# Gated squared attention, gated convolutional recurrence and top-2 mixture of experts

A Trainium2 kernel in raw Bass, and a series of changes to it. Each change is traced through the code, then its result is given.

The kernel normalises tokens, projects them, and walks 16 groups of four heads in a software-pipelined loop of five steps per group, then runs expert jobs of 128 rows each. In the heads loop the Tensor engine makes scores and gate exponents in PSUM, the Vector engine takes magnitudes, the Scalar engine squares and exponentiates, and the Pool engine multiplies the diagonal blocks. The sums return to the Tensor engine, and the normalisation and routing for the expert jobs are threaded into the loop at the steps that `IN_HEADS` names. The SP queue moves split queries, keys and gate rows through DRAM into two alternating slots. The printed orders between engines are hand-written semaphore waits on running counts.

## The inputs

The reference program's inputs, by name, type and shape:

~~~text
L0_attn_a_x: float32 [4, 512, 128]
L0_attn_a_W: float32 [400, 128]
L0_attn_b_Wi: float32 [128, 128]
L0_attn_b_Wf: float32 [128, 128]
L0_attn_b_Wg: float32 [128, 128]
L0_attn_b_conv_i: float32 [128, 4]
L0_attn_b_conv_f: float32 [128, 4]
L0_attn_b_g_norm_weight: float32 [128]
L0_attn_b_Wo: float32 [128, 128]
L0_ffn_gate_w: float32 [8, 128]
L0_ffn_expert_bias: float32 [8]
L0_ffn_w1: float32 [8, 128, 352]
L0_ffn_w2: float32 [8, 352, 128]
L0_ffn_w3: float32 [8, 128, 352]
~~~

## The kernel

This version passes the check below. Parts that the changes do not touch are left out, as marked.

~~~python
from contextlib import ExitStack
import concourse.bass as bass
from concourse import mybir
F32 = mybir.dt.float32
BF16 = mybir.dt.bfloat16
I32 = mybir.dt.int32
U32 = mybir.dt.uint32
ALU = mybir.AluOpType
ACT = mybir.ActivationFunctionType
AX = mybir.AxisListType
ADD, SUB, MUL = ALU.add, ALU.subtract, ALU.mult
P = 128
B, T, C = 4, 512, 128
NT = B * T // P
TB = T // P
H, HS = 16, 8
VW = HS + 1
GH = 4
NG = H // GH
GROUPS = B * NG
NE, HID = 8, 352
HC = [(0, 128), (128, 128), (256, 96)]
HP = P * len(HC)
TOPK = 2
HT = NT // 2
JOBS = 23
ALL = 4 * JOBS
ROWS, OUTS = 12, 8
LN_EPS = 1e-5
LOG_EPS = 1e-7
CONV_K = 4
NEG = -1e30
OFF = [(i, j) for i in range(1, TB) for j in range(i)]
PAIR = {ij: n for n, ij in enumerate(OFF + [(j, j) for j in range(TB)])}
NOFF = len(OFF)
UNITS = 10
PAIRS = UNITS // 2
def unit_plan():
    plan = []
    for r in range(0, GH, 2):
        plan += [("diag", r), ("far", r), ("diag", r + 1), ("far", r + 1), ("mid", r)]
    return plan
PLAN = unit_plan()
def block_at(r, i, j):
    if i == j:
        return PLAN.index(("diag", r)), P * j
    if j == 1:
        return PLAN.index(("mid", r - r % 2)), 256 * (r % 2) + P * (i - 2)
    u = PLAN.index(("far", r))
    return (u, P * (i - 1)) if j == 0 else (u, 384)
def build(nc, x, W, Wi, Wf, Wg, conv_i, conv_f, gnw, Wo, gate_w, ebias, w1, w2, w3, out):
    x_rows = x.rearrange("b (t p) c -> p (b t) c", p=P)
    out_rows = out.rearrange("b (t p) c -> p (b t) c", p=P)
    xs_d = [nc.dram_tensor(f"scaled_rows{m}", [HT * TOPK * P, C], F32, kind="Internal").ap() for m in range(4)]
    parts_d = nc.dram_tensor("parts", [2, 2, H, 5, HS, T], BF16, kind="Internal").ap()
    gates_d = nc.dram_tensor("gates", [2, 2, H, 3, T], BF16, kind="Internal").ap()
    yr_d = [nc.dram_tensor(f"token_out{m}", [(HT * TOPK + JOBS) * P, C], F32, kind="Internal").ap() for m in range(4)]
    with ExitStack() as ctx:
        def sb(name, shape, dt=F32):
            return ctx.enter_context(nc.sbuf_tensor(name, shape, dt))
        def sem(name):
            return ctx.enter_context(nc.semaphore(name))
        ps = ctx.enter_context(nc.psum_tensor("ps", [P, 8, 512], F32))
# ... lines 64 to 81 left out
        WT = sb("WT", [P, 3 * C + H])
# ... lines 83 to 106 left out
        def link(ins, who="dve"):
            count[who] += 1
            engine, done = own[who]
            ins.then_inc(done, 1)
            engine.wait_ge(done, count[who])
        def bc(ap, shape):
            return ap.to_broadcast(shape)
        NORMS = [(1, 0), (1, 1), (1, 2), (1, 3), (2, 0), (2, 1), (3, 0), (3, 1), (2, 2), (2, 3), (3, 2), (3, 3)]
        def norm_number(n, b):
            return b if n == 0 else B + NORMS.index((n, b))
        def batch(b):
            return slice(TB * b, TB * b + TB)
# ... lines 119 to 128 left out
        def norm_root_half(hf):
            g = nc.gpsimd
            t = slice(HT * hf, HT * hf + HT)
            g.wait_ge(s_var, hf + 1)
            g.tensor_tensor(lnr[:, t], lnv[:, t], mhalf[:, :], ALU.pow).then_inc(s_std, 1)
        def norm_apply_half(hf):
            v = nc.vector
            v.wait_ge(s_std, hf + 1)
            for i in range(HT * hf, HT * hf + HT):
                v.tensor_scalar(xh[:, i, :], xt[:, i, :], mv[:, i, 0:1], lnr[:, i:i + 1], SUB, MUL).then_inc(s_norm, 1)
        def norm_stats(n, b):
            v = nc.vector
# ... lines 141 to 153 left out
        def norm_root(n, b):
            g = nc.gpsimd
            g.wait_ge(s_var, 2 + NORMS.index((n, b)) + 1)
            g.tensor_tensor(lnr[:, batch(b)], lnv[:, batch(b)], mhalf[:, 0:TB], ALU.pow).then_inc(s_std, 1)
        def norm_apply(n, b):
            v = nc.vector
            v.wait_ge(s_xTp, norm_number(n - 1, b) + 1)
            v.wait_ge(s_std, 2 + NORMS.index((n, b)) + 1)
            for i in range(TB * b, TB * b + TB):
                v.tensor_scalar(xh[:, i, :], xt[:, i, :], mv[:, i, 0:1], lnr[:, i:i + 1], SUB, MUL).then_inc(s_norm, 1)
        def turn_tensor(n, b, bank):
            pe = nc.tensor
            pe.wait_ge(s_norm, TB * (norm_number(n, b) + 1))
            for k in range(TB):
                ins = pe.transpose(ps[:, bank, P * k:P * k + P], xh[:, TB * b + k, :], ident[:, :])
            ins.then_inc(s_xTp, 1)
        def turn_scalar(n, b, bank):
            a = nc.scalar
            a.wait_ge(s_xTp, norm_number(n, b) + 1)
            stored = {1: hf_of(b), 2: 1 + hf_of(b), 3: 1 + hf_of(b)}.get(n, 0)
            if stored:
                a.wait_ge(s_xs, 32 * stored)
            a.activation(xT[:, 512 * b:512 * b + 512], ps[:, bank, :], ACT.Copy).then_inc(s_xT, 1)
        def hf_of(b):
            return b // 2
# ... lines 179 to 207 left out
        jobf = sb("jobf", [P, JOBS])
        job_expert = sb("job_expert", [P, 2, JOBS], I32)
        room = sb("room", [P, (2 * B + B) * T])
        qk = room[:, 0:2 * B * T].rearrange("p (n b t) -> p n b t", n=2, b=B)
        GT = room[0:H, 2 * B * T:3 * B * T].rearrange("p (b t) -> p b t", b=B)
        w13 = room[:, 0:NE * 2 * HID].rearrange("p (e m h) -> p e m h", e=NE, m=2)
        room2 = sb("room2", [P, 2 * 3 * T])
        part = room2[:, :].bitcast(BF16).rearrange("p (a n k t) -> p a n k t", a=2, n=2, k=3)
        rest = sb("rest", [P, 2, T])
        inlane = rest[:, :, :].rearrange("p n t -> p (n t)").bitcast(BF16).rearrange("p (r l) -> p r l", r=TOPK * HT)
        tiled = sb("tiled", [P, ROWS * C])
        rows = tiled[:, :].rearrange("p (n c) -> p n c", n=ROWS)
        def gate_keys(G, r):
            own, n = slice(96, 102), T // 2
            free = xh[own, (2 + G % 2) * TB:(3 + G % 2) * TB, :].rearrange("p i c -> p (i c)")
            other = (WT[own, 0:n], keys[own, :]) if G % 2 else (tiled[own, 8 * C:8 * C + n], tiled[own, 8 * C + n:12 * C])
            return (free[:, 0:n], free[:, n:2 * n], *other)[r].bitcast(BF16)
        gp = tiled[0:H, :].bitcast(BF16).rearrange("h (n k t) -> h n k t", n=2, k=3)
        w2s = room2[:, 0:NE * len(HC) * C].rearrange("p (e k c) -> p e k c", e=NE, k=len(HC))
        att = ctx.enter_context(ExitStack())
        def asb(name, shape, dt=F32):
            return att.enter_context(nc.sbuf_tensor(name, shape, dt))
        keys = asb("keys", [P, T // 2])
        QS = asb("QS", [102, 2, 8, T], BF16)
        KS = asb("KS", [102, 2, 8, T], BF16)
        PP = asb("PP", [P, 2, UNITS, 512])
        mx = asb("mx", [P, B, 2])
        mxa = asb("mxa", [P, B, 2])
        fs = asb("fs", [P, B])
        feps = asb("feps", [P, B])
        va = asb("va", [P, NT, H, VW])
        z = asb("z", [P, NT, H])
        az = asb("az", [P, NT, H])
        lg = asb("lg", [P, NT, H])
        Gt = asb("Gt", [P, B, TB, H])
        Ct = asb("Ct", [P, B, TB, H])
        dec = asb("dec", [P, B, NOFF, H])
        rowf = asb("rowf", [P, B, TB, H])
        gr = rest[0:H, 0, :]
        vp = asb("vp", [P, 2, NOFF, H, VW])
        A = asb("A", [P, 3, 1024])
# ... lines 249 to 251 left out
        E = asb("E", [P, 4, 512])
        OT = asb("OT", [P, 7, P])
        tmp = asb("tmp", [P, 3, GH, VW])
        YS = asb("YS", [P, TB, H, VW])
# ... lines 256 to 293 left out
        BK_S, BK_D, BK_OFF, BK_DIA, BK_T = 0, 4, 5, 6, 7
        NCONST = 17
        PARTS, GPARTS = 9, 5
        STACKS = 16 * 7
        STORES = 16 * 10
        def proj_sync():
            sp = nc.sync
            for b in range(B):
                sp.dma_start(xt[:, TB * b:TB * b + TB, :], x_rows[:, TB * b:TB * b + TB, :]).then_inc(s_x, 16)
            sp.dma_start(Wrows[:, :, :], W[0:3 * C, :].rearrange("(n p) c -> p n c", p=P)).then_inc(s_w, 16)
            sp.dma_start(Wgr[:, :], W[3 * C:3 * C + H, :]).then_inc(s_w, 16)
            sp.dma_start(gwr[:, :], gate_w).then_inc(s_w, 16)
            sp.dma_start(ebt[:, :], ebias.partition_broadcast(P)).then_inc(s_eb, 16)
        def fill_sync():
            sp = nc.sync
            sp.wait_ge(s_const, 4)
            for t in (QS, KS):
                rows96 = t[72:96].rearrange("p s h t -> p (s h t)").bitcast(F32).rearrange("p (n c) -> p n c", c=C)
                sp.dma_start(rows96, bc(zeros[0:24, :].unsqueeze(1), [24, rows96.shape[1], C])).then_inc(s_fill, 16)
            wide = KS[96:102].rearrange("p s h t -> p (s h t)").bitcast(F32).rearrange("p (n c) -> p n c", c=C)
            sp.dma_start(wide, bc(zeros[0:6, :].unsqueeze(1), [6, wide.shape[1], C])).then_inc(s_fill, 16)
            gates = QS[96:102].rearrange("p s h (n c) -> p (s h n) c", c=P)
            sp.dma_start(gates, bc(onesb[0:6, :].unsqueeze(1), [6, gates.shape[1], P])).then_inc(s_fill, 16)
        def keys_sync(G):
            sp, b = nc.sync, G // NG
            if G < 2:
                sp.wait_ge(s_vzp, 3 + G)
                for r in range(GH):
                    gates = gate_keys(G, r)[0:3].rearrange("p (n c) -> p n c", c=P)
                    sp.dma_start(gates, bc(onesb[0:3, :].unsqueeze(1), [3, gates.shape[1], P])).then_inc(s_keys[G], 16)
            else:
                sp.wait_ge(s_D, GH * (G - 1))
            for r in range(GH):
                sp.dma_start(gate_keys(G, r)[3:6], gates_d[b % 2, 1, GH * (G % NG) + r]).then_inc(s_keys[G % 2], 16)
        def stack_sync(n):
            sp, b, half, slot = nc.sync, n // 2, n % 2, n % 2
            if half == 0:
                sp.wait_ge(s_part, PARTS * (b + 1))
                if b >= 2:
                    sp.wait_ge(s_stack[0], STACKS * (b - 1))
                    sp.wait_ge(s_stack[1], STACKS * (b - 1))
                for which, pieces in ((0, 3), (1, 5)):
                    for k in range(pieces):
                        sp.dma_start(parts_d[b % 2, which, :, k, :, :], part[:, b % 2, which, k % 3, :]).then_inc(s_store, 16)
                sp.wait_ge(s_gpart, GPARTS * (b + 1))
                for n2 in range(2):
                    sp.dma_start(gates_d[b % 2, n2], gp[:, n2, :, :]).then_inc(s_store, 16)
                sp.wait_ge(s_store, STORES * (b + 1))
            if n >= 2:
                sp.wait_ge(s_S, PAIRS * 2 * (n - 1))
                sp.wait_ge(s_D, 8 * (n - 1))
            heads = slice(8 * half, 8 * half + 8)
            for k in range(3):
                sp.dma_start(QS[24 * k:24 * k + 24, slot, :, :],
                             parts_d[b % 2, 0, heads, 0:3, :, :].rearrange("h k d t -> (k d) h t")).then_inc(s_stack[slot], 16)
                sp.dma_start(KS[24 * k:24 * k + 24, slot, :, :],
                             parts_d[b % 2, 1, heads, k:k + 3, :, :].rearrange("h k d t -> (k d) h t")).then_inc(s_stack[slot], 16)
            sp.dma_start(QS[96:99, slot, :, :], gates_d[b % 2, 0, heads].rearrange("h k t -> k h t")).then_inc(s_stack[slot], 16)
            keys_sync(2 * n)
            keys_sync(2 * n + 1)
        def const_pool():
            g = nc.gpsimd
            def part1(t, v):
                link(g.memset(t[:], v), who="pool")
            def triangle(t, op, fill, base, pattern, cm):
                g.affine_select(out=t[:], in_=t[:], compare_op=op, fill=fill, base=base,
                                pattern=pattern, channel_multiplier=cm).then_inc(s_const, 1)
# ... lines 361 to 364 left out
            g.memset(zeros[:, :], 0.0).then_inc(s_const, 1)
            g.memset(onesb[:, :], 1.0).then_inc(s_const, 1)
            g.memset(ones[:, :], 1.0).then_inc(s_const, 1)
            g.memset(va[:, :, :, HS:VW], 1.0).then_inc(s_const, 1)
# ... lines 369 to 377 left out
            triangle(trib, ALU.is_ge, 0.0, -1, [[1, P]], -1)
            g.iota(iom8[:, :], [[1, NE]], base=-8, channel_multiplier=0, allow_small_or_imprecise_dtypes=True).then_inc(s_const, 1)
            g.iota(iojob[:, :], [[1, JOBS]], base=0, channel_multiplier=0, allow_small_or_imprecise_dtypes=True).then_inc(s_const, 1)
            g.iota(io128[:, :], [[P, HT]], base=0, channel_multiplier=0, allow_small_or_imprecise_dtypes=True).then_inc(s_const, 1)
            g.iota(iolane[:, :], [[1, P]], base=0, channel_multiplier=0, allow_small_or_imprecise_dtypes=True).then_inc(s_const, 1)
            g.iota(idhi[:, :], [[1, 1]], base=HT * TOPK, channel_multiplier=HT * TOPK, allow_small_or_imprecise_dtypes=True).then_inc(s_const, 1)
            g.iota(idpad[:, :], [[P, JOBS]], base=HT * TOPK * (P + 1), channel_multiplier=1, allow_small_or_imprecise_dtypes=True).then_inc(s_const, 1)
            g.iota(idlo[:, :, :], [[1, TOPK], [TOPK, HT]], base=0, channel_multiplier=0, allow_small_or_imprecise_dtypes=True).then_inc(s_const, 1)
            part1(carry1, 1.0)
            g.memset(carry1[:, :, 0:1], 0.0).then_inc(s_const, 1)
# ... lines 388 to 390 left out
        def bound_pool(hf):
            g = nc.gpsimd
            g.wait_ge(s_mx, 4 * (hf + 1))
            b2 = slice(2 * hf, 2 * hf + 2)
            g.partition_all_reduce(mxa[:, b2, :].rearrange("p b n -> p (b n)"), mx[:, b2, :].rearrange("p b n -> p (b n)"),
                                   P, bass.bass_isa.ReduceOp.max).then_inc(s_mxa, 1)
        def weights_tensor():
            pe = nc.tensor
            pe.wait_ge(s_const, 1)
            pe.wait_ge(s_w, 48)
            for n in range(3):
                pe.transpose(ps[:, 7, P * n:P * n + P], Wrows[:, n, :], ident[:, :])
            pe.transpose(ps[:, 7, 3 * P:3 * P + H], Wgr[:, :], ident[0:H, 0:H])
            pe.transpose(ps[:, 7, 3 * P + H:3 * P + H + NE], gwr[:, :], ident[0:NE, 0:NE]).then_inc(s_wT, 1)
        def proj_tensor(b):
# ... lines 406 to 412 left out
            for n in range(2):
                if b:
                    pe.wait_ge(s_qk, 2 * b - 1 + n)
                pe.matmul(ps[:, 2 + n, :], WT[:, C * n:C * n + C], xT[:, T * b:T * b + T],
                          start=True, stop=True).then_inc(s_qkp, 1)
            if b:
                pe.wait_ge(s_vz, 2 * b)
            for t in range(TB):
                i = TB * b + t
                ins = pe.matmul(ps[:, 4 + t // 2, 256 * (t % 2):256 * (t % 2) + C + H], xT[:, P * i:P * i + P],
                                WT[:, 2 * C:3 * C + H], start=True, stop=True)
            ins.then_inc(s_vzp, 1)
        def gates_tensor(hf):
            pe = nc.tensor
# ... lines 427 to 443 left out
        def proj_scalar(b):
            a = nc.scalar
            if b == 0:
                a.wait_ge(s_wT, 1)
                a.activation(WT[:, :], ps[:, 7, 0:3 * C + H], ACT.Copy).then_inc(s_wTc, 1)
                a.activation(gwT[:, :], ps[:, 7, 3 * C + H:3 * C + H + NE], ACT.Copy).then_inc(s_wTc, 1)
            turn_scalar(0, b, b % 2)
            for n in range(2):
                a.wait_ge(s_qkp, 2 * b + n + 1)
                a.activation(qk[:, n, b, :], ps[:, 2 + n, :], ACT.Copy).then_inc(s_qk, 1)
            a.wait_ge(s_vzp, b + 1)
            a.wait_ge(s_const, 6)
            for t in range(0, TB, 2):
# ... lines 457 to 461 left out
        def gates_scalar(hf):
            a = nc.scalar
            t = slice(HT * hf, HT * hf + HT)
            a.wait_ge(s_vz, 4 * (hf + 1))
            link(a.activation(az[:, t], z[:, t], ACT.Abs), who="act")
            link(a.activation(az[:, t], az[:, t], ACT.Exp, scale=-1.0), who="act")
            a.activation(az[:, t], az[:, t], ACT.Ln, bias=1.0).then_inc(s_l, 1)
        def decays_scalar(hf):
            a = nc.scalar
            b2 = slice(2 * hf, 2 * hf + 2)
            a.wait_ge(s_dif, hf + 1)
            a.activation(dec[:, b2], dec[:, b2], ACT.Exp).then_inc(s_exp, 1)
            a.activation(rowf[:, b2, 1:TB, :], rowf[:, b2, 1:TB, :], ACT.Exp).then_inc(s_exp, 1)
        def gates_vector(hf):
# ... lines 476 to 484 left out
            for i in range(2, TB):
                link(v.tensor_tensor(Ct[:, b2, i, :], Ct[:, b2, i - 1, :], whole[:, :, i - 1], ADD))
            v.tensor_tensor(Gt[:, b2, 1:TB, :], Ct[:, b2, 1:TB, :], own[:, :, 1:TB], ADD).then_inc(s_gt, 1)
            v.wait_ge(s_gt, hf + 1)
            n = 0
# ... lines 490 to 493 left out
        def gate_rows_vector(b):
            v = nc.vector
            v.wait_ge(s_gTp, b + 1)
            v.tensor_copy(GT[:, b, :], ps[0:H, 7, :]).then_inc(s_gT, 1)
        def bound_vector(hf):
            v = nc.vector
            for b in range(2 * hf, 2 * hf + 2):
                for n in range(2):
                    v.wait_ge(s_qk, 2 * b + n + 1)
                    v.tensor_reduce(mx[:, b, n:n + 1], qk[:, n, b, :], AX.X, ALU.max, apply_absolute_value=True).then_inc(s_mx, 1)
        def bound_scale_vector(hf):
            v = nc.vector
# ... lines 506 to 552 left out
                v.wait_ge(s_gpart, gdone + 4)
                v.tensor_scalar(gp[:, 1, :, :], gp[:, 0, :, :], -1.0, None, MUL).then_inc(s_gpart, 1)
        def decayed_pool(b, n):
            g = nc.gpsimd
            if n == 0:
                g.wait_ge(s_exp, 2 * (b // 2) + 2)
                g.wait_ge(s_vz, 2 * b + 2)
                if b >= 2:
                    g.wait_ge(s_pv, 2 * NG * (b - 1))
            j = OFF[n][1]
            g.tensor_tensor(vp[:, b % 2, n, :, :], va[:, TB * b + j, :, :],
                            bc(dec[:, b, n, :].unsqueeze(2), [P, H, VW]), MUL).then_inc(s_vp, 1)
        AT_OFF, AT_DIA = PAIRS + 3, PAIRS + 4
        AT_TAKE_OFF, AT_TAKE_DIA = PAIRS + 2, PAIRS + 3
        AT_TURN_OFF, AT_TURN_DIA = 2 * PAIRS + 1, 2 * PAIRS + 2
        LAST = PAIRS * (GROUPS + 1) + 4
        def at(U, offset, stage):
            G, n = divmod(U - offset, PAIRS)
            if 0 <= G < GROUPS and n == 0:
                stage(G)
        def heads_of(p):
            return [PLAN[u][1] for u in (2 * p, 2 * p + 1) if PLAN[u][0] == "diag"]
        def scores_tensor(G, p):
            pe = nc.tensor
            b, g = divmod(G, NG)
            n, half = 2 * b + g // 2, g % 2
            slot = n % 2
            U = PAIRS * G + p
            if p == 0 and half == 0:
                pe.wait_ge(s_stack[slot], STACKS * (b + 1))
            if p == 0:
                pe.wait_ge(s_keys[G % 2], 16 * GH * (G // 2 + 2))
            if U >= 2:
                pe.wait_ge(s_A, U - 1)
            for u in (2 * p, 2 * p + 1):
                kind, r = PLAN[u]
                bank = ps[:, BK_S + 2 * (U % 2) + u % 2, :]
                def block(col, width, r, j, t0):
                    h = 4 * half + r
                    return pe.matmul(bank[:, col:col + width], KS[:, slot, h, P * j:P * j + P],
                                     QS[:, slot, h, t0:t0 + width], start=True, stop=True)
                if kind == "diag":
                    for j in range(TB):
                        ins = block(P * j, P, r, j, P * j)
                elif kind == "far":
                    block(0, 384, r, 0, P)
                    ins = block(384, P, r, 2, 3 * P)
                else:
                    block(0, 256, r, 1, 2 * P)
                    ins = block(256, 256, r + 1, 1, 2 * P)
            ins.then_inc(s_S, 1)
            for r in heads_of(p):
                hh = GH * G + r
                if hh:
                    pe.wait_ge(s_E, hh)
                h = 4 * half + r
                dst = ps[:, BK_D, :]
                for j in range(TB):
                    pe.matmul(dst[:, P * j:P * j + P], gate_keys(G, r)[:, P * j:P * j + P], QS[96:102, slot, h, P * j:P * j + P],
                              start=(j == 0), stop=False, skip_group_check=True)
                pe.matmul(dst, identb[:, :], negmask[:, :, :].rearrange("p j t -> p (j t)"), start=False, stop=True,
                          skip_group_check=True).then_inc(s_D, 1)
        def off_sums_tensor(G):
            pe = nc.tensor
            b, g = divmod(G, NG)
            pe.wait_ge(s_vp, NOFF * (b + 1))
            pe.wait_ge(s_Q, PAIRS * (G + 1))
            if G:
                pe.wait_ge(s_Y, 2 * G - 1)
            for n, (i, j) in enumerate(OFF):
                for r in range(GH):
                    u, col = block_at(r, i, j)
                    ins = pe.matmul(ps[32 * r:32 * r + VW, BK_OFF, P * i:P * i + P], vp[:, b % 2, n, GH * g + r, :],
                                    PP[:, G % 2, u, col:col + P], start=(n == 0), stop=False, skip_group_check=True)
            ins.then_inc(s_pv, 1)
        def diagonal_sums_tensor(G):
            pe = nc.tensor
            b, g = divmod(G, NG)
            pe.wait_ge(s_PD, GH * (G + 1))
            if G:
                pe.wait_ge(s_Y, 2 * G)
            for j in range(TB):
                for r in range(GH):
                    u, col = block_at(r, j, j)
                    ins = pe.matmul(ps[32 * r:32 * r + VW, BK_DIA, P * j:P * j + P], va[:, TB * b + j, GH * g + r, :],
                                    PP[:, G % 2, u, col:col + P], start=(j == 0), stop=False, skip_group_check=True)
            ins.then_inc(s_pv, 1)
        def turn_sums_tensor(G, part2):
            pe = nc.tensor
            pe.wait_ge(s_Od if part2 else s_Oo, G + 1)
            bank = BK_DIA if part2 else BK_OFF
            for k in range(4) if part2 else range(3):
                ins = pe.transpose(ps[:, bank, P * k:P * k + P], OT[:, (3 if part2 else 0) + k, :], ident[:, :])
            ins.then_inc(s_OT, 1)
        def heads_tensor():
            pe = nc.tensor
            pe.wait_ge(s_gT, B)
            pe.wait_ge(s_vz, 2 * B)
            pe.wait_ge(s_zb, 2)
            pe.wait_ge(s_fill, 64)
            pe.wait_ge(s_const, 8)
            for U in range(LAST):
                if U < PAIRS * GROUPS:
                    scores_tensor(*divmod(U, PAIRS))
                at(U, AT_OFF, off_sums_tensor)
                at(U, AT_DIA, diagonal_sums_tensor)
                at(U, AT_TURN_OFF, lambda G: turn_sums_tensor(G, False))
                at(U, AT_TURN_DIA, lambda G: turn_sums_tensor(G, True))
                prepare_heads_tensor(U)
                if U in TAIL:
                    job_tensor(TAIL.index(U))
        def heads_vector():
            v = nc.vector
            v.wait_ge(s_vz, 2 * B)
            for k in (BK_OFF, BK_DIA):
                v.memset(ps[:, k, :], 0.0).then_inc(s_zb, 1)
            for U in range(LAST):
                if U < PAIRS * GROUPS:
                    v.wait_ge(s_S, U + 1)
                    if U >= 3:
                        v.wait_ge(s_Q, U - 2)
                    bank = BK_S + 2 * (U % 2)
                    v.tensor_scalar(A[:, U % 3, :].bitcast(I32), ps[:, bank:bank + 2, :].rearrange("p k t -> p (k t)").bitcast(I32),
# ... lines 676 to 684 left out
        def combine_vector(G, part2):
# ... lines 686 to 690 left out
            if not part2:
                v.tensor_tensor(tmp[:], turned[:, 0:3], bc(rowf[:, b, 1:TB, hs].unsqueeze(3), [P, 3, GH, VW]), MUL).then_inc(s_Y, 1)
                return
            v.wait_ge(s_Y, 2 * G + 1)
            link(v.tensor_copy(YS[:, 0, hs, :], turned[:, 0]))
            v.tensor_tensor(YS[:, 1:TB, hs, :], turned[:, 1:4], tmp[:], ADD).then_inc(s_Y, 1)
            v.wait_ge(s_Y, 2 * G + 2)
            if g == NG - 1:
                link(v.reciprocal(rn[:, :, :], YS[:, :, :, HS]))
# ... lines 700 to 703 left out
        def square_scalar(G, p):
            a = nc.scalar
            U = PAIRS * G + p
            a.wait_ge(s_A, U + 1)
            if G >= 2 and p == 0:
                a.wait_ge(s_pv, 2 * (G - 1))
            a.activation(PP[:, G % 2, 2 * p:2 * p + 2, :].rearrange("p k t -> p (k t)"), A[:, U % 3, :], ACT.Square,
                         bias=feps[:, G // NG:G // NG + 1]).then_inc(s_Q, 1)
        def gate_scalar(G, r):
            a = nc.scalar
            hh = GH * G + r
            a.wait_ge(s_D, hh + 1)
            if hh >= 4:
                a.wait_ge(s_PD, hh - 3)
            a.activation(E[:, hh % 4, :], ps[:, BK_D, :], ACT.Exp).then_inc(s_E, 1)
        def take_sums_scalar(G, diagonal):
            a = nc.scalar
            a.wait_ge(s_pv, 2 * G + 1 + diagonal)
            if G:
                a.wait_ge(s_OT, 2 * G - 1 + diagonal)
# ... lines 724 to 742 left out
        def heads_pool():
            g = nc.gpsimd
            for G in range(GROUPS):
                for r in range(GH):
                    u = PLAN.index(("diag", r))
                    hh = GH * G + r
                    g.wait_ge(s_E, hh + 1)
                    g.wait_ge(s_Q, PAIRS * G + u // 2 + 1)
                    w = PP[:, G % 2, u, :]
                    g.tensor_tensor(w, w, E[:, hh % 4, :], MUL).then_inc(s_PD, 1)
                    prepare_heads_pool(hh)
                    n = GH * (G % NG) + r - GH - 2
# ... lines 755 to 812 left out
        s_u = sem("s_u")
        s_rec = sem("s_rec")
        s_og = sem("s_og")
        s_sq = sem("s_sq")
        s_ho = sem("s_ho")
        s_ms = sem("s_ms")
        s_rt = sem("s_rt")
        s_xr = sem("s_xr")
        BK_A, BK_B, BK_R, BK_Y, BK_F, BK_I, BK_X = 0, 1, 3, 4, 5, 6, 7
        TAIL = [81, 83, 85, 87]
        IN_HEADS = {'stats0': 28, 'apply0': 32, 'turn0': 34, 'stats1': 48, 'apply1': 51, 'turn1': 53, 'logits': 54,
                    'softmax': 55, 'exp': 56, 'top': 57, 'first': 58, 'second': 59, 'ranks': 60, 'weigh': 60, 'scale0': 61,
                    'scale1': 62, 'slots': 61, 'spread': 62, 'high': 62, 'lanes0': 63, 'lanes1': 63, 'number': 64, 'ids': 65, 'experts': 66, 'stats2': 68, 'apply2': 77, 'turn2': 79}
        ROOTS_IN_HEADS = {24: 0, 40: 1, 56: 2}
        IN_FIRST = {'stats': 4, 'apply': 5, 'turn': 6, 'logits': 7, 'softmax': 8, 'exp': 8, 'top': 9, 'first': 10, 'second': 11,
                    'ranks': 12, 'weigh': 12, 'scale': (12, 13), 'slots': 13, 'spread': 14, 'lanes': (15, 16), 'number': 17,
                    'ids': 17, 'experts': 18, 'taps': 19}
        IN_LATER = {'add x': (5, 6), 'stats x': (6, 7), 'apply x': (7, 8), 'turn x': (8, 9), 'project': (9, 10),
                    'sigmoids': (9, 10), 'recur': (9, 10), 'squares': (10, 11), 'finish': (10, 11), 'means': (10, 12), 'out': (11, 13),
                    'stats y': (12, 14), 'apply y': (13, 15), 'turn y': (14, 15),
                    'logits': 16, 'softmax': 17, 'exp': 17, 'top': 18, 'first': 18, 'second': 19, 'ranks': 19, 'weigh': 20,
                    'scale': (20, 21), 'slots': 20, 'spread': 21, 'lanes': (21, 22), 'number': 22, 'ids': 22, 'experts': 22}
        ADDS_IN_LAST = (6, 7)
        X_USES = [("turn", 1, 0), ("turn", 1, 1), ("logits", 0), ("ranks", 0), ("number", 0), ("turn", 1, 2), ("turn", 1, 3),
                  ("logits", 1), ("ranks", 1), ("number", 1)]
        for m in (1, 2):
            X_USES += [("turn", 2, 2 * m - 2), ("turn", 2, 2 * m - 1), ("means", 2 * m - 2), ("means", 2 * m - 1),
                       ("turn", 3, 2 * m - 2), ("turn", 3, 2 * m - 1), ("logits", m + 1), ("ranks", m + 1), ("number", m + 1)]
        def bank_x_tensor(*which):
            n = X_USES.index(which)
            if n == 0:
                return
            kind, k = X_USES[n - 1][0], X_USES[n - 1][-1]
            if kind == "turn":
                nc.tensor.wait_ge(s_xT, norm_number(*X_USES[n - 1][1:]) + 1)
            elif kind == "means":
                nc.tensor.wait_ge(s_ms, k + 1)
            else:
                nc.tensor.wait_ge({"logits": s_rd, "ranks": s_rk, "number": s_id}[kind], k + 1)
        def turn_x_tensor(n, b):
            bank_x_tensor("turn", n, b)
            turn_tensor(n, b, BK_X)
# ... lines 855 to 863 left out
        def prepare_tensor(m, stage):
# ... lines 865 to 873 left out
            if stage == "ranks":
# ... lines 875 to 877 left out
                pe.matmul(ps[:, BK_X, 0:64], trib[:, :], flat, start=True, stop=True)
                pe.matmul(ps[:, BK_X, 64:128], onesb[:, :], flat, start=True, stop=True).then_inc(s_rank, 1)
            if stage == "number":
                bank_x_tensor("number", m)
# ... lines 882 to 888 left out
        def prepare_scalar(m, stage):
            a = nc.scalar
            if stage == "exp":
                a.wait_ge(s_rd, m + 1)
                a.activation(L8[:], L8[:], ACT.Exp).then_inc(s_re, 1)
            if stage == "high":
                a.wait_ge(s_eq, m + 1)
                a.activation(injobid[:, :, 0, :], injob[:], ACT.Copy, scale=idhi[:, 0:1]).then_inc(s_in, 1)
        def scale_scalar(m, part2):
            a = nc.scalar
            hf = m % 2
            a.wait_ge(s_wts, m + 1)
            for i in range(TB * part2, TB * part2 + TB):
                for k in range(TOPK):
                    ins = a.activation(xs[:, i, k, :], xh[:, HT * hf + i, :], ACT.Copy, scale=wts[:, k, i:i + 1])
            ins.then_inc(s_scaled, 1)
        def prepare_vector(m, stage):
            v = nc.vector
            hf = m % 2
            def e8(ap):
                return bc(ap.unsqueeze(2), [P, HT, NE])
            def both(ap):
                return bc(ap.unsqueeze(1), [P, TOPK, HT, NE])
            def iom():
                return bc(iom8[:, :].unsqueeze(1), [P, HT, NE])
# ... lines 914 to 958 left out
            if stage == "spread":
# ... lines 960 to 966 left out
                wide = [P, TOPK * HT, JOBS]
                v.tensor_tensor(injob[:], bc(iojob[:, :].unsqueeze(1), wide), bc(flat.unsqueeze(2), wide), ALU.is_equal).then_inc(s_eq, 1)
                v.wait_ge(s_eq, m + 1)
                v.tensor_tensor(injobid[:, :, 1, :], injob[:], bc(idlo[:].rearrange("p k t -> p (k t)").unsqueeze(2), wide), MUL).then_inc(s_in, 1)
            for k in range(TOPK):
                if stage != f"lanes{k}":
                    continue
                half = [P, HT, P]
                v.tensor_tensor(inlane[:, HT * k:HT * k + HT, :], bc(iolane[:, :].unsqueeze(1), half),
                                bc(lane[:, k, :].unsqueeze(2), half), ALU.is_equal).then_inc(s_lane, 1)
            if stage == "ids":
                v.wait_ge(s_idp, m + 1)
# ... lines 979 to 989 left out
        VECTOR_STAGES = ("softmax", "top", "first", "second", "weigh", "slots", "spread", "lanes0", "lanes1", "ids", "experts")
        def prepare_heads_tensor(U):
            for b in range(3):
                if U == IN_HEADS[f"turn{b}"]:
                    turn_x_tensor(1, b)
            for stage in ("logits", "ranks", "number"):
                if U == IN_HEADS[stage]:
                    prepare_tensor(0, stage)
        def prepare_heads_scalar(U, exp):
            if exp and U == IN_HEADS["exp"]:
                prepare_scalar(0, "exp")
# ... lines 1001 to 1017 left out
        def prepare_heads_pool(hh):
            if hh in ROOTS_IN_HEADS:
                norm_root(1, ROOTS_IN_HEADS[hh])
            if hh >= GROUPS * GH - ROWS + 1:
                gather_pool(hh - (GROUPS * GH - ROWS + 1))
        def scaled_sync(m):
            sp = nc.sync
            flat = xs_d[m].rearrange("(p i k) c -> p i k c", p=P, i=HT)
            for k in range(2):
                sp.wait_ge(s_scaled, 2 * m + k + 1)
                sp.dma_start(flat[:, TB * k:TB * k + TB], xs[:, TB * k:TB * k + TB]).then_inc(s_xs, 16)
        def gather_pool(J):
# ... lines 1030 to 1036 left out
            if J >= ROWS:
                g.wait_ge(s_tp, turns(J - ROWS))
            g.indirect_dma_start(rows[:, J % ROWS, :], None, xs_d[m],
                                 bass.IndirectOffsetOnAxis(ap=id_in[:, m % 2, s:s + 1], axis=0)).then_inc(s_row[J % ROWS], 16)
        def return_pool(J):
            g = nc.gpsimd
            m, s = divmod(J, JOBS)
            g.wait_ge(s_y, J + 1)
            g.indirect_dma_start(yr_d[m], bass.IndirectOffsetOnAxis(ap=id_out[:, m % 2, s:s + 1], axis=0),
                                 ysb[:, J % OUTS, :], None).then_inc(s_ret[J % OUTS], 16)
# ... lines 1047 to 1056 left out
        def add_vector(layer, b):
            v = nc.vector
            v.wait_ge(s_back[b % 2], 16 * (2 * layer + b // 2 + 1))
            y = yb[:, b % 2]
            link(v.tensor_tensor(y[:, :, 0, :], y[:, :, 0, :], y[:, :, 1, :], ADD))
            v.tensor_tensor(xt[:, batch(b), :], xt[:, batch(b), :], y[:, :, 0, :], ADD).then_inc(s_xm, 1)
        def steps(m, t):
            return (JOBS + 2) * m + t + 2
        def turns(J):
            m, s = divmod(J, JOBS)
            return steps(m, s - 1)
        def turn_tensor_step(m, t):
# ... lines 1069 to 1072 left out
            if 0 <= t - 1 < JOBS:
                J = JOBS * m + t - 1
# ... lines 1075 to 1077 left out
            if t + 1 < JOBS:
                J = JOBS * m + t + 1
                pe.wait_ge(s_row[J % ROWS], 16 * (J // ROWS + 1))
                ins = pe.transpose(ps[:, BK_R, 3 * P:4 * P], rows[:, J % ROWS, :], ident[:, :])
            ins.then_inc(s_tp, 1)
# ... lines 1083 to 1093 left out
        def load_expert(J):
            m, s = divmod(J, JOBS)
            experts[J] = nc.tensor.value_load(job_expert[0:1, m % 2, s:s + 1], min_val=0, max_val=NE - 1)
        def up_tensor(J):
# ... lines 1098 to 1104 left out
            if J:
                pe.wait_ge(s_silu, J)
            pe.matmul(ps[:, BK_A, 0:HID], turned[:, n % 2, 3, :], w13[:, bass.ds(e, 1), 0, :].squeeze(1), start=True, stop=True).then_inc(s_AB, 1)
            if J >= 2:
                pe.wait_ge(s_hid, J - 1)
            pe.matmul(ps[:, BK_B + J % 2, 0:HID], turned[:, n % 2, 3, :], w13[:, bass.ds(e, 1), 1, :].squeeze(1), start=True, stop=True).then_inc(s_AB, 1)
            if s + 1 < JOBS:
                load_expert(J + 1)
# ... lines 1113 to 1124 left out
        def job_tensor(J):
            pe = nc.tensor
            m, s = divmod(J, JOBS)
            if J == 0:
                pe.wait_ge(s_ww, 16 * 5)
                pe.wait_ge(s_A, PAIRS * GROUPS)
                pe.wait_ge(s_E, GROUPS * GH)
            if s == 0:
                pe.wait_ge(s_job, m + 1)
# ... lines 1134 to 1167 left out
        def silu_scalar(J):
            a = nc.scalar
            a.wait_ge(s_AB, 2 * J + 1)
            if J >= 2:
                a.wait_ge(s_hid, J - 1)
            a.activation(silu[:, J % 2, :], ps[:, BK_A, 0:HID], ACT.Silu).then_inc(s_silu, 1)
        def take_out_scalar(J):
            a = nc.scalar
            a.wait_ge(s_yp, J + 1)
            if J >= OUTS:
                a.wait_ge(s_ret[J % OUTS], 16 * (J // OUTS))
            a.activation(ysb[:, J % OUTS, :], ps[:, BK_Y, 0:P], ACT.Copy).then_inc(s_y, 1)
# ... lines 1180 to 1222 left out
        def mix_vector(J):
            v = nc.vector
            m, s = divmod(J, JOBS)
            v.wait_ge(s_silu, J + 1)
            v.wait_ge(s_AB, 2 * J + 2)
            if J >= 2:
                v.wait_ge(s_tp, steps(*divmod(J - 2, JOBS)) + 1)
            v.tensor_tensor(hid[:, J % 2, 0:HID], silu[:, J % 2, :], ps[:, BK_B + J % 2, 0:HID], MUL).then_inc(s_hid, 1)
        def job_vector(J):
            v = nc.vector
            m, s = divmod(J, JOBS)
            if J == 0:
                v.wait_ge(s_D, GROUPS * GH)
                link(v.memset(hid[:, :, HID:HP], 0.0))
            mix_vector(J)
            between_vector(m, s)
# ... lines 1239 to 1278 left out
        def rec_sync():
            sp = nc.sync
            sp.wait_ge(s_S, PAIRS * GROUPS)
            sp.wait_ge(s_D, GROUPS * GH)
            for k, w in enumerate((Wf, Wi, Wg)):
                sp.dma_start(win[:, k, :], w).then_inc(s_wh, 16)
# ... lines 1285 to 1288 left out
        def taps_vector():
            v = nc.vector
            v.wait_ge(s_wh, 16 * 7)
            for k in range(2):
                for tap in range(CONV_K):
                    v.tensor_tensor(wtap[:, k, tap, :], win[:, k, :], cw[:, k, :, tap], MUL).then_inc(s_wtap, 1)
            v.tensor_scalar(gnh[:, :], gn[:, :], -0.5, None, MUL).then_inc(s_gnh, 1)
        def project_tensor(b):
# ... lines 1297 to 1309 left out
            pe.wait_ge(s_th, b + 1)
            pe.matmul(ps[:, BK_F, :], win[:, 2, :], xT[:, T * b:T * b + T], start=True, stop=True).then_inc(s_raw, 1)
        def sigmoids_scalar(b):
            a = nc.scalar
            a.wait_ge(s_raw, 3 * b + 1)
            if b >= 2:
                a.wait_ge(s_rec, b - 1)
                a.wait_ge(s_og, b - 1)
            a.activation(th[:, b % 2, :], ps[:, BK_F, :], ACT.Tanh, scale=0.5).then_inc(s_th, 1)
            a.wait_ge(s_raw, 3 * b + 2)
            a.activation(si[:, b % 2, :], ps[:, BK_I, :], ACT.Silu).then_inc(s_si, 1)
# ... lines 1321 to 1339 left out
        def squares_scalar(b):
            a = nc.scalar
            a.wait_ge(s_rec, b + 1)
            if b >= 2:
                a.wait_ge(s_ho, b - 1)
            a.activation(osq[:, b % 2, :], rec[:, b % 2, :], ACT.Square, scale=0.5).then_inc(s_sq, 1)
        def out_bank(b):
            return BK_I if b % 2 else BK_F
# ... lines 1348 to 1359 left out
        def means_vector(b):
            v = nc.vector
            v.wait_ge(s_ho, b + 1)
            v.tensor_scalar(msq[:, b, :], ps[:, BK_X, 0:TB], 1.0 / C, LN_EPS, MUL, ADD).then_inc(s_ms, 1)
        def rms_pool(b):
            g = nc.gpsimd
            g.wait_ge(s_ms, b + 1)
            g.tensor_tensor(rms[:, b, :], msq[:, b, :], mhalf[:, 0:TB], ALU.pow).then_inc(s_rt, 1)
        def output_vector(b):
            v = nc.vector
            v.wait_ge(s_rt, b + 1)
            for t in range(TB):
                i = TB * b + t
                v.scalar_tensor_tensor(xt[:, i, :], ps[:, out_bank(b), P * t:P * t + P], rms[:, b, t:t + 1], xt[:, i, :], MUL, ADD).then_inc(s_xr, 1)
# ... lines 1374 to 1389 left out
        def fetch_behind(J):
            m, s = divmod(J, JOBS)
            return J - ROWS if m == 0 else max(JOBS * m - 3 + s // 2, J - 9)
# ... lines 1393 to 1428 left out
        def _(g):
            const_pool()
            heads_pool()
            gather_pool(ROWS - 1)
            jobs_pool()
# ... lines 1434 to 1483 left out
_INS = ['L0_attn_a_x', 'L0_attn_a_W', 'L0_attn_b_Wi', 'L0_attn_b_Wf', 'L0_attn_b_Wg', 'L0_attn_b_conv_i',
        'L0_attn_b_conv_f', 'L0_attn_b_g_norm_weight', 'L0_attn_b_Wo', 'L0_ffn_gate_w', 'L0_ffn_expert_bias',
        'L0_ffn_w1', 'L0_ffn_w2', 'L0_ffn_w3']
def kernel(**inputs):
# ... lines 1488 to 1493 left out
    for name in _INS:
        a = _np.ascontiguousarray(inputs[name])
        arrays[f"in_{name}_dram"] = a
        args.append(nc.dram_tensor(f"in_{name}_dram", a.shape, _mybir.dt.from_np(a.dtype), kind="ExternalInput").ap())
    args.append(nc.dram_tensor("out_0_dram", (B, T, C), F32, kind="ExternalOutput").ap())
# ... lines 1499 to 1502 left out
~~~

## The check

Each version is built for the chip and then run in the instruction-level simulator with its race detector on. The run must end, and the outputs must be finite and agree with the reference within bounds. A version can fail by a data race (a PSUM bank conflict among them), a semaphore race, a deadlock, NaN or inf, wrong values, a read of memory that it has not written, or a refusal by the build. The simulator fills memory that was never written with NaN and refuses most reads of bytes that still belong to an earlier tile.

## Change 1, to the kernel above

~~~diff
--- before.py
+++ after.py
@@ -217,17 +217,15 @@
         inlane = rest[:, :, :].rearrange("p n t -> p (n t)").bitcast(BF16).rearrange("p (r l) -> p r l", r=TOPK * HT)
         tiled = sb("tiled", [P, ROWS * C])
         rows = tiled[:, :].rearrange("p (n c) -> p n c", n=ROWS)
-        def gate_keys(G, r):
-            own, n = slice(96, 102), T // 2
-            free = xh[own, (2 + G % 2) * TB:(3 + G % 2) * TB, :].rearrange("p i c -> p (i c)")
-            other = (WT[own, 0:n], keys[own, :]) if G % 2 else (tiled[own, 8 * C:8 * C + n], tiled[own, 8 * C + n:12 * C])
-            return (free[:, 0:n], free[:, n:2 * n], *other)[r].bitcast(BF16)
+        def gate_keys(G, pair):
+            own = slice(96, 102)
+            home = (xh[own, 3 * TB:4 * TB, :].rearrange("p i c -> p (i c)"), xT[own, 3 * T:4 * T]) if G % 2 else                 (tiled[own, 8 * C:12 * C], xT[own, 2 * T:3 * T])
+            return home[pair].bitcast(BF16).rearrange("p (h t) -> p h t", h=2)
         gp = tiled[0:H, :].bitcast(BF16).rearrange("h (n k t) -> h n k t", n=2, k=3)
         w2s = room2[:, 0:NE * len(HC) * C].rearrange("p (e k c) -> p e k c", e=NE, k=len(HC))
         att = ctx.enter_context(ExitStack())
         def asb(name, shape, dt=F32):
             return att.enter_context(nc.sbuf_tensor(name, shape, dt))
-        keys = asb("keys", [P, T // 2])
         QS = asb("QS", [102, 2, 8, T], BF16)
         KS = asb("KS", [102, 2, 8, T], BF16)
         PP = asb("PP", [P, 2, UNITS, 512])
@@ -314,17 +312,24 @@
             sp.dma_start(wide, bc(zeros[0:6, :].unsqueeze(1), [6, wide.shape[1], C])).then_inc(s_fill, 16)
             gates = QS[96:102].rearrange("p s h (n c) -> p (s h n) c", c=P)
             sp.dma_start(gates, bc(onesb[0:6, :].unsqueeze(1), [6, gates.shape[1], P])).then_inc(s_fill, 16)
+            ones_sync(0, 0)
+        def ones_sync(G, pair):
+            gates = gate_keys(G, pair)[0:3].rearrange("p h (n c) -> p (h n) c", c=P)
+            nc.sync.dma_start(gates, bc(onesb[0:3, :].unsqueeze(1), [3, gates.shape[1], P])).then_inc(s_keys[G % 2], 16)
         def keys_sync(G):
             sp, b = nc.sync, G // NG
-            if G < 2:
-                sp.wait_ge(s_vzp, 3 + G)
-                for r in range(GH):
-                    gates = gate_keys(G, r)[0:3].rearrange("p (n c) -> p n c", c=P)
-                    sp.dma_start(gates, bc(onesb[0:3, :].unsqueeze(1), [3, gates.shape[1], P])).then_inc(s_keys[G], 16)
-            else:
+            if G == 0:
+                sp.wait_ge(s_vzp, 3)
+                ones_sync(0, 1)
+            if G == 1:
+                sp.wait_ge(s_vzp, 4)
+                ones_sync(1, 0)
+                ones_sync(1, 1)
+            if G >= 2:
                 sp.wait_ge(s_D, GH * (G - 1))
-            for r in range(GH):
-                sp.dma_start(gate_keys(G, r)[3:6], gates_d[b % 2, 1, GH * (G % NG) + r]).then_inc(s_keys[G % 2], 16)
+            for pair in range(2):
+                h = GH * (G % NG) + 2 * pair
+                sp.dma_start(gate_keys(G, pair)[3:6], gates_d[b % 2, 1, h:h + 2].rearrange("h k t -> k h t")).then_inc(s_keys[G % 2], 16)
         def stack_sync(n):
             sp, b, half, slot = nc.sync, n // 2, n % 2, n % 2
             if half == 0:
@@ -581,7 +586,7 @@
             if p == 0 and half == 0:
                 pe.wait_ge(s_stack[slot], STACKS * (b + 1))
             if p == 0:
-                pe.wait_ge(s_keys[G % 2], 16 * GH * (G // 2 + 2))
+                pe.wait_ge(s_keys[G % 2], 16 * 2 * (G // 2 + 2))
             if U >= 2:
                 pe.wait_ge(s_A, U - 1)
             for u in (2 * p, 2 * p + 1):
@@ -608,7 +613,7 @@
                 h = 4 * half + r
                 dst = ps[:, BK_D, :]
                 for j in range(TB):
-                    pe.matmul(dst[:, P * j:P * j + P], gate_keys(G, r)[:, P * j:P * j + P], QS[96:102, slot, h, P * j:P * j + P],
+                    pe.matmul(dst[:, P * j:P * j + P], gate_keys(G, r // 2)[:, r % 2, P * j:P * j + P], QS[96:102, slot, h, P * j:P * j + P],
                               start=(j == 0), stop=False, skip_group_check=True)
                 pe.matmul(dst, identb[:, :], negmask[:, :, :].rearrange("p j t -> p (j t)"), start=False, stop=True,
                           skip_group_check=True).then_inc(s_D, 1)
@@ -822,7 +827,7 @@
         TAIL = [81, 83, 85, 87]
         IN_HEADS = {'stats0': 28, 'apply0': 32, 'turn0': 34, 'stats1': 48, 'apply1': 51, 'turn1': 53, 'logits': 54,
                     'softmax': 55, 'exp': 56, 'top': 57, 'first': 58, 'second': 59, 'ranks': 60, 'weigh': 60, 'scale0': 61,
-                    'scale1': 62, 'slots': 61, 'spread': 62, 'high': 62, 'lanes0': 63, 'lanes1': 63, 'number': 64, 'ids': 65, 'experts': 66, 'stats2': 68, 'apply2': 77, 'turn2': 79}
+                    'scale1': 62, 'slots': 61, 'spread': 62, 'high': 62, 'lanes0': 63, 'lanes1': 63, 'number': 64, 'ids': 65, 'experts': 66, 'stats2': 68, 'apply2': 72, 'turn2': 77}
         ROOTS_IN_HEADS = {24: 0, 40: 1, 56: 2}
         IN_FIRST = {'stats': 4, 'apply': 5, 'turn': 6, 'logits': 7, 'softmax': 8, 'exp': 8, 'top': 9, 'first': 10, 'second': 11,
                     'ranks': 12, 'weigh': 12, 'scale': (12, 13), 'slots': 13, 'spread': 14, 'lanes': (15, 16), 'number': 17,
~~~

The change packs gate keys two heads per DMA into `tiled`, `xh` and `xT`, drops the `keys` buffer, halves the `s_keys` threshold, and moves `apply2` and `turn2` earlier. Two things are to be checked: whether every `gate_keys` home is free from its first `ones_sync` write until its last matmul read, and whether the `s_keys` threshold is reached only after all DMAs its group needs have landed.

Pair 1 of the odd groups lives in `xT[own, 3 * T:4 * T]`. Group 13 is loaded there once `s_D` reaches 48, and its heads 2 and 3 are read in Tensor steps 67 and 68. `turn_scalar` holds its write of `xT` for `s_xs`, the stores out of `xs`: `xs` occupies `xT`, 8 · 2 · 128 = 2048 columns. `'scale1': 62` runs `scale_scalar(0, 1)` on all partitions, and `i = 6`, `k = 0` starts at column 6 · 256 = 1536 = 3T.

That call waits for `s_wts`. By step 62 the Tensor engine has waited for 224 on `s_keys[1]`, group 11; 256, group 13, is awaited in step 65. The write is unordered with group 13's load and destroys unread keys. Its `i = 4, 5` also hit the even home, whose head 3 of group 12 is read in step 63; group 13's load, released before step 62, collides first.

On `s_keys`, groups 0 and 1 each have two fills and two loads, 64 = `16 * 2 * 2`; each later group adds 32 after its home was read. That count holds; `xT` races.

Verdict: it fails with a data race.

Result: the version failed with a data race.

~~~text
RaceCondition: Single-core race (core 0)
WRITE(xT) without proper synchronization with prior op WRITE(xT) that updates s_keys1 to 256, but this WRITE only waited on s_keys1 >= 224. The prior op is SDMA packets on HWDGE queue of SP (qSPDynamicHW) engines 0,1,2 (#132 on engine 0).
Prior Instruction I-226 :  SP DMACopy out=[dt.bfloat16@xT_set+408576:[[4096, 3], [512, 2], [1, 512]]] in=[dt.bfloat16@gates_set+82944:[[512, 3], [1536, 2], [1, 512]]] queue=qSPDynamicHW mode=Copy oob_is_err=True cce_op=AluOpType.bypass single_packet=False ant_dge_precooked=True  update:S[s_keys1]+=16
Current Instruction I-1813 : ACT Activation out=[dt.float32@xT_set+1536:[[2048, 128], [1, 128]]] in=[dt.float32@xh_set+768:[[2048, 128], [1, 128]], 0, dt.float32@wts_set+6:[[16, 128], [1, 1]], 0] func=ActivationFunctionType.Copy 
~~~

## Change 2, to the kernel above

~~~diff
--- before.py
+++ after.py
@@ -562,9 +562,9 @@
             j = OFF[n][1]
             g.tensor_tensor(vp[:, b % 2, n, :, :], va[:, TB * b + j, :, :],
                             bc(dec[:, b, n, :].unsqueeze(2), [P, H, VW]), MUL).then_inc(s_vp, 1)
-        AT_OFF, AT_DIA = PAIRS + 3, PAIRS + 4
-        AT_TAKE_OFF, AT_TAKE_DIA = PAIRS + 2, PAIRS + 3
-        AT_TURN_OFF, AT_TURN_DIA = 2 * PAIRS + 1, 2 * PAIRS + 2
+        AT_OFF, AT_DIA = (PAIRS + 1, PAIRS + 2, PAIRS + 3), (PAIRS + 4, PAIRS + 5)
+        AT_TAKE_OFF, AT_TAKE_DIA = PAIRS + 2, PAIRS + 4
+        AT_TURN_OFF, AT_TURN_DIA = 2 * PAIRS - 1, 2 * PAIRS + 2
         LAST = PAIRS * (GROUPS + 1) + 4
         def at(U, offset, stage):
             G, n = divmod(U - offset, PAIRS)
@@ -581,7 +581,7 @@
             if p == 0 and half == 0:
                 pe.wait_ge(s_stack[slot], STACKS * (b + 1))
             if p == 0:
-                pe.wait_ge(s_keys[G % 2], 16 * GH * (G // 2 + 2))
+                pe.wait_ge(s_keys[G % 2], 16 * 2 * (G // 2 + 2))
             if U >= 2:
                 pe.wait_ge(s_A, U - 1)
             for u in (2 * p, 2 * p + 1):
@@ -612,31 +612,36 @@
                               start=(j == 0), stop=False, skip_group_check=True)
                 pe.matmul(dst, identb[:, :], negmask[:, :, :].rearrange("p j t -> p (j t)"), start=False, stop=True,
                           skip_group_check=True).then_inc(s_D, 1)
-        def off_sums_tensor(G):
+        def off_sums_tensor(G, portion):
             pe = nc.tensor
             b, g = divmod(G, NG)
-            pe.wait_ge(s_vp, NOFF * (b + 1))
-            pe.wait_ge(s_Q, PAIRS * (G + 1))
-            if G:
-                pe.wait_ge(s_Y, 2 * G - 1)
-            for n, (i, j) in enumerate(OFF):
+            if portion == 0:
+                pe.wait_ge(s_vp, NOFF * (b + 1))
+                pe.wait_ge(s_Q, PAIRS * (G + 1))
+                if G:
+                    pe.wait_ge(s_Y, 2 * G - 1)
+            for n in range(2 * portion, 2 * portion + 2):
+                i, j = OFF[n]
                 for r in range(GH):
                     u, col = block_at(r, i, j)
                     ins = pe.matmul(ps[32 * r:32 * r + VW, BK_OFF, P * i:P * i + P], vp[:, b % 2, n, GH * g + r, :],
                                     PP[:, G % 2, u, col:col + P], start=(n == 0), stop=False, skip_group_check=True)
-            ins.then_inc(s_pv, 1)
-        def diagonal_sums_tensor(G):
+            if portion == 2:
+                ins.then_inc(s_pv, 1)
+        def diagonal_sums_tensor(G, portion):
             pe = nc.tensor
             b, g = divmod(G, NG)
-            pe.wait_ge(s_PD, GH * (G + 1))
-            if G:
-                pe.wait_ge(s_Y, 2 * G)
-            for j in range(TB):
+            if portion == 0:
+                pe.wait_ge(s_PD, GH * (G + 1))
+                if G:
+                    pe.wait_ge(s_Y, 2 * G)
+            for j in range(2 * portion, 2 * portion + 2):
                 for r in range(GH):
                     u, col = block_at(r, j, j)
                     ins = pe.matmul(ps[32 * r:32 * r + VW, BK_DIA, P * j:P * j + P], va[:, TB * b + j, GH * g + r, :],
                                     PP[:, G % 2, u, col:col + P], start=(j == 0), stop=False, skip_group_check=True)
-            ins.then_inc(s_pv, 1)
+            if portion == 1:
+                ins.then_inc(s_pv, 1)
         def turn_sums_tensor(G, part2):
             pe = nc.tensor
             pe.wait_ge(s_Od if part2 else s_Oo, G + 1)
@@ -651,11 +656,15 @@
             pe.wait_ge(s_zb, 2)
             pe.wait_ge(s_fill, 64)
             pe.wait_ge(s_const, 8)
+            for k in range(16):
+                pe.matmul(ps[:, BK_T, :], identb[:, :], negmask[:, :, :].rearrange("p j t -> p (j t)"), start=True, stop=True)
             for U in range(LAST):
                 if U < PAIRS * GROUPS:
                     scores_tensor(*divmod(U, PAIRS))
-                at(U, AT_OFF, off_sums_tensor)
-                at(U, AT_DIA, diagonal_sums_tensor)
+                for portion in range(3):
+                    at(U, AT_OFF[portion], lambda G: off_sums_tensor(G, portion))
+                for portion in range(2):
+                    at(U, AT_DIA[portion], lambda G: diagonal_sums_tensor(G, portion))
                 at(U, AT_TURN_OFF, lambda G: turn_sums_tensor(G, False))
                 at(U, AT_TURN_DIA, lambda G: turn_sums_tensor(G, True))
                 prepare_heads_tensor(U)
~~~

The change splits the off-diagonal and diagonal sums into portions at new steps, adds sixteen matmuls into `BK_T`, and waits for `16 * 2 * (G // 2 + 2)` on `s_keys`. Two things are to be checked: whether the new steps leave no circular wait through `s_pv`, `s_Oo` and `s_Y`, and whether that `s_keys` count implies that all DMAs issued by `keys_sync` for the group have landed.

For group G the off-diagonal portions run in Tensor steps 5G+6 to 5G+8, and the last posts `s_pv` 2G+1; the diagonal ones run in 5G+9 and 5G+10 and post 2G+2. The turn that waits for `s_Oo` is in step 5G+9, and the next group's portion 0, which waits for `s_Y` of 2G+1, is in step 5G+11. These printed waits lead from one group to the next and none needs its own result, so they close no circle.

`keys_sync(0)` still issues four fills of rows 0 to 2 and then four loads of rows 3 to 5, all on `s_keys[0]`, with no wait between them: 8 · 16 = 128. The Tensor engine's wait for group 0 is now `16 * 2 * (0 + 2)` = 64. The four fills alone reach 64, and so can a mix of partial counts, since the Trainium skill's DMA page says that engines finish independently and DMAs in flight on one semaphore fill each other's count.

The wait can pass with rows 3 to 5 of `gate_keys` not landed: a semaphore race.

Verdict: it fails with a semaphore race.

Result: the version failed with a semaphore race.

~~~text
SemaphoreRace: PE (I-3141) waits for semaphore $137 s_keys0 >= 64, which can be met by SP (I-87) (incremented it to 16), SP (I-88) (incremented it to 32), SP (I-89) (incremented it to 48), SP (I-90) (incremented it to 64) and also by SP (I-91) (incremented it to 80), SP (I-92) (incremented it to 96), SP (I-93) (incremented it to 112), SP (I-94) (incremented it to 128): on hardware the wait may pass after either.
~~~

## Change 3, to the kernel above

~~~diff
--- before.py
+++ after.py
@@ -822,7 +822,7 @@
         TAIL = [81, 83, 85, 87]
         IN_HEADS = {'stats0': 28, 'apply0': 32, 'turn0': 34, 'stats1': 48, 'apply1': 51, 'turn1': 53, 'logits': 54,
                     'softmax': 55, 'exp': 56, 'top': 57, 'first': 58, 'second': 59, 'ranks': 60, 'weigh': 60, 'scale0': 61,
-                    'scale1': 62, 'slots': 61, 'spread': 62, 'high': 62, 'lanes0': 63, 'lanes1': 63, 'number': 64, 'ids': 65, 'experts': 66, 'stats2': 68, 'apply2': 77, 'turn2': 79}
+                    'scale1': 62, 'slots': 61, 'spread': 62, 'high': 62, 'lanes0': 63, 'lanes1': 63, 'number': 64, 'ids': 65, 'experts': 66, 'stats2': 68, 'apply2': 72, 'turn2': 77}
         ROOTS_IN_HEADS = {24: 0, 40: 1, 56: 2}
         IN_FIRST = {'stats': 4, 'apply': 5, 'turn': 6, 'logits': 7, 'softmax': 8, 'exp': 8, 'top': 9, 'first': 10, 'second': 11,
                     'ranks': 12, 'weigh': 12, 'scale': (12, 13), 'slots': 13, 'spread': 14, 'lanes': (15, 16), 'number': 17,
~~~

The change moves `apply2` from step 77 to 72 and `turn2` from step 79 to 77 within the heads loop. Two things are to be checked: whether the last reads of `gate_keys` in batch 2 of `xh` are complete before `norm_apply(1, 2)` overwrites those bytes, and whether the Pool's `norm_root(1, 2)` can post `s_std` without needing anything the Vector engine issues after that wait.

`gate_keys` keeps heads 0 and 1 of even groups in batch 2 of `xh`; odd groups use batch 3. The last even group is 14. Tensor step 70 awaits `16 * GH * (G // 2 + 2)` = 576, all 8 + 7 · 4 = 36 DMAs on `s_keys[0]`, and steps 70 and 71 read heads 0 and 1. Vector step 72 opens with `v.wait_ge(s_S, U + 1)`, 73, posted by the step-72 scores behind those reads. The Trainium skill's TensorE page has matmuls complete in program order, so batch 2 is free when `norm_apply(1, 2)` writes it.

That call needs `s_std` of 5. `ROOTS_IN_HEADS` puts the root behind Pool head 56, which needs `s_E` of 57 and `s_Q` of 71; the root needs `s_var` of 5, from `stats2` in Vector step 68. Tensor step 71 waits for `s_E` of 57 at head 57, ahead of the scores that Vector step 72 has seen. The square behind `s_Q` 71 needs `s_A` of 71, from Vector step 70, and `s_pv` of 26, from Tensor step 69. The gathers of heads 53 to 55, in front of the root, read the ids of Vector step 65 and the rows stored behind the scale steps 61 and 62. All of these precede the new wait. The turn in Tensor step 77 waits for `s_norm` of 28, which `norm_apply(1, 2)` posts.

Verdict: it passes the check.

Result: the version passed the check.
